# Semaphore bookkeeping: starting counts for the handshake semaphores, and reassignment of the DMA semaphores for clearing and scattering

A Trainium2 kernel in raw Bass, reviewed for correctness before it was run.

## The reference

~~~python
import numpy as np
import jax
import jax.numpy as jnp
def _softmax(x, axis=-1):
    return jax.nn.softmax(x, axis=axis)
def _gelu(x):
    return jax.nn.gelu(x, approximate=True)
def _silu(x):
    return jax.nn.silu(x)
def _sigmoid(x):
    return jax.nn.sigmoid(x)
def _layernorm(x, axis=-1, eps=1e-05):
    m = jnp.mean(x, axis=axis, keepdims=True)
    v = jnp.var(x, axis=axis, keepdims=True)
    return (x - m) / jnp.sqrt(v + eps)
def _scatter_add(tgt, idx, src, axis=0):
    return tgt.at[idx].add(src)
def _segment_sum(src, seg, n):
    return jax.ops.segment_sum(src, seg, n)
kernel_name = 'mk_gnn_ffn_d2_gnn_r32_c839fc'
def setup_inputs(seed: int=0):
    np.random.seed(seed)
    _w = jnp.asarray
    def _rec_inputs():
        import jax
        import jax.numpy as jnp
        _gk = jax.random.key(seed)
        x = -0.0003713 + 1 * jax.random.normal(jax.random.fold_in(_gk, 1), (3125, 256), jnp.float32)
        src = jax.random.randint(jax.random.fold_in(_gk, 2), (50000,), 0, 3125, jnp.int32)
        dst = jax.random.randint(jax.random.fold_in(_gk, 3), (50000,), 0, 3125, jnp.int32)
        _o = jnp.argsort(dst, stable=True)
        src = src[_o]
        dst = dst[_o]
        return (x, src, dst)
    x, src, dst = _rec_inputs()
    def _L0_gnn_setup():
        import jax, jax.numpy as jnp
        import numpy as np
        N_NODES = 50000
        key = jax.random.key(seed)
        k1, k2, k3 = jax.random.split(key, 3)
        x = jax.random.normal(k1, (N_NODES, 256), dtype=jnp.float32)
        edge_index = jax.random.randint(k2, (2, 50000), 0, N_NODES, dtype=jnp.int64)
        W = jax.random.normal(k3, (256, 256), dtype=jnp.float32) / np.sqrt(256.0)
        b = jnp.zeros((256,), dtype=jnp.float32)
        return {'x': x, 'edge_index': edge_index, 'W': W, 'b': b}
    _L0_gnn_all = _L0_gnn_setup()
    _L0_gnn_in = {k: v for k, v in _L0_gnn_all.items() if k in ('W', 'b')}
    del _L0_gnn_all
    def _L0_ffn_setup():
        import jax, jax.numpy as jnp
        import numpy as np
        DIM = 256
        H = 8
        D = 64
        G = 64
        INNER = H * D
        SCALE = D ** (-0.5)
        key = jax.random.key(seed)
        ks = jax.random.split(key, 12)
        B, N = (4, 512)
        x = jax.random.normal(ks[0], (B, N, DIM), dtype=jnp.float32)
        s = lambda fan_in: 1.0 / np.sqrt(fan_in)
        W_fx = jax.random.normal(ks[1], (DIM, INNER), dtype=jnp.float32) * s(DIM)
        b_fx = jnp.zeros((INNER,), dtype=jnp.float32)
        W_x = jax.random.normal(ks[2], (DIM, INNER), dtype=jnp.float32) * s(DIM)
        b_x = jnp.zeros((INNER,), dtype=jnp.float32)
        A = jax.random.normal(ks[3], (G, D), dtype=jnp.float32)
        Q, _ = jnp.linalg.qr(A.T)
        W_slice = Q[:, :G].astype(jnp.float32)
        b_slice = jnp.zeros((G,), dtype=jnp.float32)
        W_q = jax.random.normal(ks[4], (D, D), dtype=jnp.float32) * s(D)
        W_k = jax.random.normal(ks[5], (D, D), dtype=jnp.float32) * s(D)
        W_v = jax.random.normal(ks[6], (D, D), dtype=jnp.float32) * s(D)
        W_out = jax.random.normal(ks[7], (INNER, DIM), dtype=jnp.float32) * s(INNER)
        b_out = jnp.zeros((DIM,), dtype=jnp.float32)
        temperature = jnp.ones((1, H, 1, 1), dtype=jnp.float32) * 0.5
        return {'x': x, 'W_fx': W_fx, 'b_fx': b_fx, 'W_x': W_x, 'b_x': b_x, 'W_slice': W_slice, 'b_slice': b_slice, 'W_q': W_q, 'W_k': W_k, 'W_v': W_v, 'W_out': W_out, 'b_out': b_out, 'temperature': temperature}
    _L0_ffn_all = _L0_ffn_setup()
    _L0_ffn_in = {k: v for k, v in _L0_ffn_all.items() if k in ('W_fx', 'b_fx', 'W_x', 'b_x', 'W_slice', 'b_slice', 'W_q', 'W_k', 'W_v', 'W_out', 'b_out', 'temperature')}
    del _L0_ffn_all
    def _L1_gnn_setup():
        import jax, jax.numpy as jnp
        import numpy as np
        N_NODES = 3125
        F_DIM = 256
        NNZ = 50000
        def _prelu(x, a):
            return jnp.where(x >= 0, x, a * x)
        def _hconv(x, W, b, src, dst, n):
            xt = x @ W
            ones = jnp.ones(src.shape, xt.dtype)
            D = jax.ops.segment_sum(ones, src, num_segments=n)
            B = jax.ops.segment_sum(ones, dst, num_segments=n)
            Dinv = jnp.where(D > 0, 1.0 / D, 0.0)
            Binv = jnp.where(B > 0, 1.0 / B, 0.0)
            m = jax.ops.segment_sum(xt[src], dst, num_segments=n) * Binv[:, None]
            out = jax.ops.segment_sum(m[dst], src, num_segments=n) * Dinv[:, None]
            return out + b
        key = jax.random.key(seed)
        k0, k1, k2, k3 = jax.random.split(key, 4)
        x = jax.random.normal(k0, (N_NODES, F_DIM), dtype=jnp.float32)
        edge_index = jax.random.randint(k1, (2, NNZ), 0, N_NODES, dtype=jnp.int32)
        scale = (2.0 / F_DIM) ** 0.5
        W1 = jax.random.normal(k2, (F_DIM, F_DIM), dtype=jnp.float32) * scale
        W2 = jax.random.normal(k3, (F_DIM, F_DIM), dtype=jnp.float32) * scale
        b1 = jnp.zeros((F_DIM,), jnp.float32)
        b2 = jnp.zeros((F_DIM,), jnp.float32)
        a = jnp.full((1,), 0.25, jnp.float32)
        return {'x': x, 'edge_index': edge_index, 'W1': W1, 'b1': b1, 'W2': W2, 'b2': b2, 'a': a}
    _L1_gnn_all = _L1_gnn_setup()
    _L1_gnn_in = {k: v for k, v in _L1_gnn_all.items() if k in ('W1', 'b1', 'W2', 'b2', 'a')}
    del _L1_gnn_all
    def _L1_ffn_setup():
        import jax, jax.numpy as jnp
        import numpy as np
        B, T, D, H, E = (16, 128, 256, 512, 8)
        key = jax.random.key(seed)
        ks = jax.random.split(key, 5)
        x = jax.random.normal(ks[0], (B, T, D), dtype=jnp.float32)
        gate_w = jax.random.normal(ks[1], (D, E), dtype=jnp.float32) * 0.02
        gate_b = jnp.zeros((E,), dtype=jnp.float32)
        W1 = jax.random.normal(ks[2], (E, D, H), dtype=jnp.float32) * 0.02
        b1 = jnp.zeros((E, H), dtype=jnp.float32)
        W2 = jax.random.normal(ks[3], (E, H, D), dtype=jnp.float32) * 0.02
        b2 = jnp.zeros((E, D), dtype=jnp.float32)
        return {'x': x, 'gate_w': gate_w, 'gate_b': gate_b, 'W1': W1, 'b1': b1, 'W2': W2, 'b2': b2}
    _L1_ffn_all = _L1_ffn_setup()
    _L1_ffn_in = {k: v for k, v in _L1_ffn_all.items() if k in ('gate_w', 'gate_b', 'W1', 'b1', 'W2', 'b2')}
    del _L1_ffn_all
    return {'x': x, 'src': src, 'dst': dst, 'L0_gnn_W': _L0_gnn_in['W'], 'L0_gnn_b': _L0_gnn_in['b'], 'L0_ffn_W_fx': _L0_ffn_in['W_fx'], 'L0_ffn_b_fx': _L0_ffn_in['b_fx'], 'L0_ffn_W_x': _L0_ffn_in['W_x'], 'L0_ffn_b_x': _L0_ffn_in['b_x'], 'L0_ffn_W_slice': _L0_ffn_in['W_slice'], 'L0_ffn_b_slice': _L0_ffn_in['b_slice'], 'L0_ffn_W_q': _L0_ffn_in['W_q'], 'L0_ffn_W_k': _L0_ffn_in['W_k'], 'L0_ffn_W_v': _L0_ffn_in['W_v'], 'L0_ffn_W_out': _L0_ffn_in['W_out'], 'L0_ffn_b_out': _L0_ffn_in['b_out'], 'L0_ffn_temperature': _L0_ffn_in['temperature'], 'L1_gnn_W1': _L1_gnn_in['W1'], 'L1_gnn_b1': _L1_gnn_in['b1'], 'L1_gnn_W2': _L1_gnn_in['W2'], 'L1_gnn_b2': _L1_gnn_in['b2'], 'L1_gnn_a': _L1_gnn_in['a'], 'L1_ffn_gate_w': _L1_ffn_in['gate_w'], 'L1_ffn_gate_b': _L1_ffn_in['gate_b'], 'L1_ffn_W1': _L1_ffn_in['W1'], 'L1_ffn_b1': _L1_ffn_in['b1'], 'L1_ffn_W2': _L1_ffn_in['W2'], 'L1_ffn_b2': _L1_ffn_in['b2']}
def reference(x, src, dst, L0_gnn_W, L0_gnn_b, L0_ffn_W_fx, L0_ffn_b_fx, L0_ffn_W_x, L0_ffn_b_x, L0_ffn_W_slice, L0_ffn_b_slice, L0_ffn_W_q, L0_ffn_W_k, L0_ffn_W_v, L0_ffn_W_out, L0_ffn_b_out, L0_ffn_temperature, L1_gnn_W1, L1_gnn_b1, L1_gnn_W2, L1_gnn_b2, L1_gnn_a, L1_ffn_gate_w, L1_ffn_gate_b, L1_ffn_W1, L1_ffn_b1, L1_ffn_W2, L1_ffn_b2):
    import jax
    import jax.numpy as jnp
    def _L0_gnn_ref(x, edge_index, W, b):
        import jax, jax.numpy as jnp
        import numpy as np
        N_NODES = 50000
        n = x.shape[0]
        self_loops = jnp.arange(n, dtype=edge_index.dtype)
        src = jnp.concatenate([edge_index[0], self_loops])
        dst = jnp.concatenate([edge_index[1], self_loops])
        deg = jax.ops.segment_sum(jnp.ones_like(dst, dtype=x.dtype), dst, num_segments=n)
        dinv = jnp.where(deg > 0, jax.lax.rsqrt(deg), 0.0)
        norm = dinv[src] * dinv[dst]
        xw = x @ W
        msgs = xw[src] * norm[:, None]
        agg = jax.ops.segment_sum(msgs, dst, num_segments=n)
        return jax.nn.relu(agg + b)
    def _L0_ffn_ref(x, W_fx, b_fx, W_x, b_x, W_slice, b_slice, W_q, W_k, W_v, W_out, b_out, temperature):
        import jax, jax.numpy as jnp
        import numpy as np
        DIM = 256
        H = 8
        D = 64
        G = 64
        INNER = H * D
        SCALE = D ** (-0.5)
        B, N, _ = x.shape
        fx_mid = (x @ W_fx + b_fx).reshape(B, N, H, D).transpose(0, 2, 1, 3)
        x_mid = (x @ W_x + b_x).reshape(B, N, H, D).transpose(0, 2, 1, 3)
        temp = jnp.clip(temperature, 0.1, 5.0)
        slice_weights = jax.nn.softmax((x_mid @ W_slice + b_slice) / temp, axis=-1)
        slice_norm = slice_weights.sum(axis=2)
        slice_token = jnp.einsum('bhnc,bhng->bhgc', fx_mid, slice_weights)
        slice_token = slice_token / (slice_norm[..., None] + 1e-05)
        q = slice_token @ W_q
        k = slice_token @ W_k
        v = slice_token @ W_v
        attn = jax.nn.softmax(jnp.einsum('bhgc,bhkc->bhgk', q, k) * SCALE, axis=-1)
        out_slice = jnp.einsum('bhgk,bhkc->bhgc', attn, v)
        out_x = jnp.einsum('bhgc,bhng->bhnc', out_slice, slice_weights)
        out_x = out_x.transpose(0, 2, 1, 3).reshape(B, N, INNER)
        return out_x @ W_out + b_out
    def _L1_gnn_ref(x, edge_index, W1, b1, W2, b2, a):
        import jax, jax.numpy as jnp
        import numpy as np
        N_NODES = 3125
        F_DIM = 256
        NNZ = 50000
        def _prelu(x, a):
            return jnp.where(x >= 0, x, a * x)
        def _hconv(x, W, b, src, dst, n):
            xt = x @ W
            ones = jnp.ones(src.shape, xt.dtype)
            D = jax.ops.segment_sum(ones, src, num_segments=n)
            B = jax.ops.segment_sum(ones, dst, num_segments=n)
            Dinv = jnp.where(D > 0, 1.0 / D, 0.0)
            Binv = jnp.where(B > 0, 1.0 / B, 0.0)
            m = jax.ops.segment_sum(xt[src], dst, num_segments=n) * Binv[:, None]
            out = jax.ops.segment_sum(m[dst], src, num_segments=n) * Dinv[:, None]
            return out + b
        src, dst = (edge_index[0], edge_index[1])
        n = x.shape[0]
        h = _prelu(_hconv(x, W1, b1, src, dst, n), a)
        h = _hconv(h, W2, b2, src, dst, n) + x
        return _prelu(h, a)
    def _L1_ffn_ref(x, gate_w, gate_b, W1, b1, W2, b2):
        import jax, jax.numpy as jnp
        import numpy as np
        B, T, D, H, E = (16, 128, 256, 512, 8)
        Bb, Tt, Dd = x.shape
        Ee = gate_w.shape[1]
        xf = x.reshape(-1, Dd)
        N = xf.shape[0]
        logits = xf @ gate_w + gate_b
        probs = jax.nn.softmax(logits, axis=-1)
        top2_vals, top2_idx = jax.lax.top_k(probs, 2)
        cw = jnp.zeros((N, Ee), dtype=xf.dtype).at[jnp.arange(N)[:, None], top2_idx].add(top2_vals)
        def step(acc, params):
            w1, bb1, w2, bb2, we = params
            h = jax.nn.gelu(xf @ w1 + bb1, approximate=False)
            y = h @ w2 + bb2
            return (acc + we[:, None] * y, None)
        out, _ = jax.lax.scan(step, jnp.zeros_like(xf), (W1, b1, W2, b2, cw.T))
        return out.reshape(Bb, Tt, Dd)
    edge_index = jnp.stack([src, dst])
    x = x + _L0_gnn_ref(_layernorm(x, axis=-1), edge_index, L0_gnn_W, L0_gnn_b)
    x = x + _L0_ffn_ref(_layernorm(x, axis=-1)[None], L0_ffn_W_fx, L0_ffn_b_fx, L0_ffn_W_x, L0_ffn_b_x, L0_ffn_W_slice, L0_ffn_b_slice, L0_ffn_W_q, L0_ffn_W_k, L0_ffn_W_v, L0_ffn_W_out, L0_ffn_b_out, L0_ffn_temperature)[0]
    x = x + _L1_gnn_ref(_layernorm(x, axis=-1), edge_index, L1_gnn_W1, L1_gnn_b1, L1_gnn_W2, L1_gnn_b2, L1_gnn_a)
    x = x + _L1_ffn_ref(_layernorm(x, axis=-1)[None], L1_ffn_gate_w, L1_ffn_gate_b, L1_ffn_W1, L1_ffn_b1, L1_ffn_W2, L1_ffn_b2)[0]
    return x
_drawn_inputs = setup_inputs
def setup_inputs(seed=0):
    import zlib
    import numpy as np
    out = dict(_drawn_inputs(seed))
    spreads = {'L0_gnn_b': (0.0, 0.1),
     'L0_ffn_b_fx': (0.0, 0.1),
     'L0_ffn_b_x': (0.0, 0.8),
     'L0_ffn_b_slice': (0.0, 0.8),
     'L0_ffn_b_out': (0.0, 0.1),
     'L0_ffn_temperature': (0.5, 0.6),
     'L1_gnn_b1': (0.0, 0.1),
     'L1_gnn_b2': (0.0, 0.1),
     'L1_ffn_gate_b': (0.0, 0.8),
     'L1_ffn_b1': (0.0, 0.8),
     'L1_ffn_b2': (0.0, 0.541)}
    factors = {'L0_ffn_W_x': 8.0,
     'L0_ffn_W_slice': 8.0,
     'L0_ffn_W_q': 8.0,
     'L0_ffn_W_k': 8.0,
     'L1_ffn_gate_w': 3.448,
     'L1_ffn_W1': 4.968,
     'L1_ffn_W2': 4.646}
    for name, (base, spread) in spreads.items():
        noise = np.random.default_rng([zlib.crc32(name.encode()), seed]).standard_normal(out[name].shape)
        drawn = base * np.exp(spread * noise) if base else spread * noise
        out[name] = jnp.asarray(drawn.astype(out[name].dtype))
    for name, factor in factors.items():
        out[name] = (out[name] * factor).astype(out[name].dtype)
    return out
~~~

## The kernel before

This version passed the check below.

Parts that the change does not touch are left out, as marked.

~~~python
from contextlib import ExitStack
import numpy as np
import concourse.bass as bass
from concourse import mybir
F32, F16, I32 = mybir.dt.float32, mybir.dt.float16, mybir.dt.int32
ALU, ACT, AX = mybir.AluOpType, mybir.ActivationFunctionType, mybir.AxisListType
P = 128
N, F, E = 3125, 256, 50000
NC = -(-N // P)
NP = NC * P
LAST = N - (NC - 1) * P
KF = F // P
ET = -(-E // P)
PAD_NODE = 4095
H, G, D = 8, 64, 64
INNER = H * D
NPAIR = INNER // P
X, HID = 8, 512
KH = HID // P
TILES = (2 * N + X * (P - 1)) // P
SLOTS = TILES * P
EPS = 1e-5
U = 5
class Tally:
    def __init__(self, nc, ctx, name):
        self.sem = ctx.enter_context(nc.semaphore(name))
# ... lines 27 to 31 left out
class Chain:
    def __init__(self, eng, tally):
        self.eng, self.tally, self.done, self.off = eng, tally, 0, 0
    def __call__(self, ins):
        self.done += 1
        ins.then_inc(self.tally.sem, 1)
        self.eng.wait_ge(self.tally.sem, self.tally.at(self.done + self.off))
    def enter(self, i, per):
        self.kept, self.per = self.done, per
        self.off = i * per
    def leave(self, trips):
        assert self.done - self.kept == self.per, (self.done - self.kept, self.per)
        self.done = self.kept + trips * self.per
        self.off = 0
def build(nc, x, src, dst, g0_w, g0_b, w_fx, b_fx, w_x, b_x, w_slice, b_slice, w_q, w_k, w_v,
# ... lines 47 to 49 left out
    with ctx:
        def sb(name, shape, dt=F32):
            return ctx.enter_context(nc.sbuf_tensor(name, shape, dt))
        def tally(name):
            return Tally(nc, ctx, name)
        def dram(name, shape, dt=F32):
            return nc.dram_tensor(name, shape, dt).ap()
        XR = sb("residual", [P, NC, F])
        Z = sb("normed", [P, NC, F + 4])
        SR = sb("agg_in_out", [P, 2 * NC * F])
        S = SR[:, 0:NC * F].rearrange("p (c f) -> p c f", f=F)
        R = SR[:, NC * F:2 * NC * F].rearrange("p (c f) -> p c f", f=F)
        WT = SR[:, :].rearrange("p (c k) -> p c k", k=INNER)
        BIG = sb("weights", [P, 2 * KH * X * F])
        XB = Z[:, :, :].rearrange("p c f -> p (c f)")[:, 0:X * (HID + F)]
# ... lines 65 to 70 left out
        valid = sb("valid", [P, NC])
        lane = sb("lane", [P, 1])
        ed = sb("edges_int", [P, 2, ET], I32)
        ids = sb("edge_ids", [P, 2, ET])
        deg = sb("degree", [P, 2, NC])
        inv = sb("inverse_degree", [P, 2, NC])
        dinv = sb("dinv", [P, NC])
        stats = sb("stats", [P, NC, 2])
        rstd = sb("rstd", [P, NC])
        bnbuf = sb("bnbuf", [P, NC, 6])
        gw = sb("gnn_w", [P, 3, KF, F])
        bias = sb("bias_rows", [P, 4, F])
        slope = sb("slope", [P, 1])
        tb = sb("tb", [P, 2, F])
        tT = sb("tT", [P, 2, F])
        wk = sb("wk", [P, 2, INNER])
        wn = sb("wn", [P, 2, INNER])
        sm = sb("small", [P, 2, 64])
        sm2 = sb("expert_out", [P, 2, F])
        gix = sb("gix", [P, 4], I32)
        fix = sb("fix", [P, 4])
        ps = [ctx.enter_context(nc.psum_tensor(f"bank{k}", [P, 512], F32)) for k in range(8)]
        agg_in_dram = dram("agg_in_dram", (NP, F))
        agg_out_dram = dram("agg_out_dram", (NP, F))
        xs_dram = dram("slots_in", (SLOTS, F))
        ys_dram = dram("slots_out", (SLOTS, F))
        ld, ld2, st, cst, ch, chp, cha = (tally(n) for n in (
            "loaded", "loaded2", "stored", "constants", "dve_step", "pool_step", "act_step"))
        deg_lo, deg_hi, deg_mm, y_ready = (tally(n) for n in (
            "low_onehots", "high_onehots", "degree_tile_summed", "y_ready"))
        f_idx, f_row, f_eq, f_gx, f_ga, f_mm, f_add, f_put, f_zero = (tally(n) for n in (
            "edge_ids_ready", "ids_in_row", "same_target", "sources_gathered", "sums_gathered",
            "targets_summed", "sums_added", "sums_scattered", "sums_cleared"))
        t_in, t_tr, t_cp, t_mm, t_out = (tally(n) for n in (
            "row_tile_ready", "transposed", "transpose_copied", "product_ready", "product_used"))
        m_tr, m_cp, m_mm, m_out = (tally(n) for n in (
            "slices_transposed", "slices_copied", "second_product", "second_used"))
        n_a, n_b = tally("third_product"), tally("third_used")
        ysem = [tally(f"tile_stored{k}") for k in range(2)]
        gate = tally("pool_gate")
        gs = [tally(f"gathered{k}") for k in range(12)]
        with nc.Block() as block:
            @block.gpsimd
            def _(pool):
                step = Chain(pool, chp)
                pool.memset(ones[:], 1.0)
                pool.memset(zeros[:], 0.0)
                pool.memset(ident[:], 0.0)
                pool.memset(before[:], 1.0)
                pool.memset(after[:], 1.0)
                pool.memset(valid[:], 1.0)
                pool.memset(Z[:, :, F:F + 4], 1.0)
                pool.memset(gix[:], 0)
                pool.iota(iota16[:], [[1, P]], base=0, channel_multiplier=0,
                          allow_small_or_imprecise_dtypes=True)
                step(pool.iota(lane[:], [[0, 1]], base=0, channel_multiplier=1,
                               allow_small_or_imprecise_dtypes=True))
                pool.affine_select(out=ident[:], in_=ident[:], compare_op=ALU.not_equal, fill=1.0,
                                   base=0, pattern=[[-1, P]], channel_multiplier=1)
                pool.affine_select(out=before[:], in_=before[:], compare_op=ALU.is_gt, fill=0.0,
                                   base=0, pattern=[[1, P]], channel_multiplier=-1)
                pool.affine_select(out=after[:], in_=after[:], compare_op=ALU.is_gt, fill=0.0,
                                   base=0, pattern=[[-1, P]], channel_multiplier=1)
                pool.affine_select(out=valid[:, NC - 1:NC], in_=valid[:, NC - 1:NC],
                                   compare_op=ALU.is_gt, fill=0.0, base=LAST,
                                   pattern=[[0, 1]], channel_multiplier=-1).then_inc(cst.sem, 1)
                chp.close(step.done)
            @block.vector
            def _(dve):
                nc.vector.memset(ed[:], PAD_NODE)
                nc.vector.memset(XR[:, NC - 1, :], 0.0).then_inc(cst.sem, 1)
            @block.sync
            def _(sp):
                sp.wait_ge(cst.sem, 2)
                sp.dma_start(XR[:, 0:NC - 1, :],
# ... lines 146 to 150 left out
                                 ).then_inc(ld.sem, 16)
                    sp.dma_start(ed[full:full + 1, k, 0:E - full * ET],
                                 e[full * ET:E].rearrange("(p j) -> p j", p=1)).then_inc(ld.sem, 16)
                for k, w in enumerate((g0_w, g1_w1, g1_w2)):
                    sp.dma_start(gw[:, k, :, :], w.rearrange("(k p) f -> p k f", p=P)).then_inc(ld.sem, 16)
                for k, b in enumerate((g0_b, b_out, g1_b1, g1_b2)):
                    sp.dma_start(bias[:, k, :], b.partition_broadcast(P)).then_inc(ld.sem, 16)
                sp.dma_start(slope[:], g1_a.partition_broadcast(P)).then_inc(ld.sem, 16)
                sp.wait_ge(ld.sem, 16 * 14)
            ld.close(16 * 14)
            cst.close(2)
        EB = 17
        lo = SR[:, 0:2 * ET].rearrange("p (k j) -> p k j", k=2)
        hi = SR[:, 2 * ET:4 * ET].rearrange("p (k j) -> p k j", k=2)
        bits = SR[:, 4 * ET:8 * ET].bitcast(I32).rearrange("p (h k j) -> p h k j", h=2, k=2)
        oh_lo = BIG[:, 0:2 * EB * P // 2].bitcast(F16).rearrange("p (k t n) -> p k t n", k=2, n=P)
        oh_hi = BIG[:, 4096:4096 + EB * NC].bitcast(F16).rearrange("p (k t n) -> p k t n", k=2, n=NC)
        zero16 = zeros[:, 0:256].bitcast(F16)
        trips = ET // EB
        assert trips * EB == ET
        with nc.Block() as block:
            @block.vector
            def _(dve):
                step = Chain(dve, ch)
                nc.vector.tensor_single_scalar(bits[:, 0], ed[:], P - 1, ALU.bitwise_and)
                nc.vector.tensor_copy(ids[:], ed[:])
                step(nc.vector.tensor_single_scalar(bits[:, 1], ed[:], 7, ALU.logical_shift_right))
                nc.vector.tensor_copy(lo, bits[:, 0])
                step(nc.vector.tensor_copy(hi, bits[:, 1]))
                with dve.Fori(0, trips) as i:
                    dve.wait_ge(deg_mm.sem, i)
                    for k in range(2):
                        nc.vector.tensor_tensor(
                            oh_lo[:, k], iota16[:, :].unsqueeze(1).to_broadcast([P, EB, P]),
                            lo[:, k, bass.ds(i * EB, EB)].unsqueeze(2).to_broadcast([P, EB, P]),
                            ALU.is_equal).then_inc(deg_lo.sem, 1)
                        nc.vector.tensor_tensor(
                            oh_hi[:, k], iota16[:, 0:NC].unsqueeze(1).to_broadcast([P, EB, NC]),
                            hi[:, k, bass.ds(i * EB, EB)].unsqueeze(2).to_broadcast([P, EB, NC]),
                            ALU.is_equal).then_inc(deg_hi.sem, 1)
                dve.wait_ge(deg_mm.sem, trips + 1)
                for k in range(2):
                    nc.vector.tensor_copy(deg[:, k, :], ps[k][:, 0:NC])
                step(nc.vector.tensor_scalar(dinv[:], ps[1][:, 0:NC], 1.0, None, ALU.add))
                step(nc.vector.tensor_scalar(inv[:], deg[:], 1.0, None, ALU.max))
                nc.vector.reciprocal(dinv[:], dinv[:])
                step(nc.vector.reciprocal(inv[:], inv[:]))
                step(nc.vector.tensor_scalar(deg[:], deg[:], 1.0, None, ALU.min))
                nc.vector.tensor_tensor(inv[:], inv[:], deg[:], ALU.mult).then_inc(y_ready.sem, 1)
                ch.close(step.done)
            @block.tensor
            def _(pe):
                for k in range(2):
                    nc.tensor.matmul(ps[k][:, 0:NC], zero16[:, 0:P], zero16[:, 0:NC], start=True, stop=False)
                with pe.Fori(0, trips) as i:
                    pe.wait_ge(deg_lo.sem, 2 * i + 2)
                    pe.wait_ge(deg_hi.sem, 2 * i + 2)
                    for k in range(2):
                        for t in range(EB):
                            last = nc.tensor.matmul(ps[k][:, 0:NC], oh_lo[:, k, t, :], oh_hi[:, k, t, :],
                                                    start=False, stop=False)
                    last.then_inc(deg_mm.sem, 1)
                for k in range(2):
                    last = nc.tensor.matmul(ps[k][:, 0:NC], zero16[:, 0:P], zero16[:, 0:NC],
                                            start=False, stop=True)
                last.then_inc(deg_mm.sem, 1)
            @block.scalar
            def _(act):
                act.wait_ge(y_ready.sem, 1)
                nc.scalar.activation(dinv[:], dinv[:], ACT.Sqrt).then_inc(y_ready.sem, 1)
        def row(t3, c):
            return t3[:, bass.ds(c, 1), 0:F].rearrange("p a f -> p (a f)")
        def normalise():
            with nc.Block() as block:
                @block.vector
                def _(dve):
                    step = Chain(dve, ch)
                    with dve.Fori(0, NC) as c:
                        nc.vector.bn_stats(bnbuf[:, bass.ds(c, 1), :].rearrange("p a f -> p (a f)"), row(XR, c)
                                           ).then_inc(t_out.sem, 1)
                    dve.wait_ge(t_out.sem, t_out.at(NC))
                    for c in range(NC):
                        last = nc.vector.bn_aggr(stats[:, c, :], bnbuf[:, c, :])
                    step(last)
                    step(nc.vector.tensor_scalar(rstd[:], stats[:, :, 1], EPS, None, ALU.add))
                    nc.vector.reciprocal(rstd[:], rstd[:]).then_inc(t_in.sem, 1)
                    dve.wait_ge(t_cp.sem, t_cp.at(1))
                    with dve.Fori(0, NC) as c:
# ... lines 239 to 243 left out
                            rstd[:, one], ALU.subtract, ALU.mult)
                    ch.close(step.done)
                @block.scalar
                def _(act):
                    act.wait_ge(t_in.sem, t_in.at(1))
                    nc.scalar.activation(rstd[:], rstd[:], ACT.Sqrt).then_inc(t_cp.sem, 1)
            t_in.close(1)
            t_cp.close(1)
            t_out.close(NC)
        def scaled_copy(dst3, src3, scale):
            with nc.Block() as block:
                @block.vector
                def _(dve):
                    step = Chain(dve, ch)
                    with dve.Fori(0, NC) as c:
                        one = bass.ds(c, 1)
                        nc.vector.tensor_scalar(
                            dst3[:, one, 0:F].rearrange("p a f -> p (a f)"),
                            src3[:, one, 0:F].rearrange("p a f -> p (a f)"),
                            scale[:, one] if scale is not None else 1.0, None, ALU.mult)
                    ch.close(step.done)
        def sum_over_edges(a, b):
            with nc.Block() as block:
                @block.sync
                def _(sp):
                    sp.dma_start(agg_in_dram.rearrange("(c p) f -> p c f", p=P), S).then_inc(st.sem, 16)
                    sp.wait_ge(st.sem, st.at(16))
                @block.gpsimd
                def _(pool):
                    for c in range(NC):
                        pool.dma_start(agg_out_dram[c * P:(c + 1) * P, :], zeros[:, 0:F]).then_inc(f_zero.sem, 16)
                    pool.wait_ge(f_zero.sem, f_zero.at(16 * NC))
            st.close(16)
            f_zero.close(16 * NC)
            with nc.Block() as block:
                @block.vector
                def _(dve):
                    step = Chain(dve, ch)
                    with dve.Fori(0, ET) as j:
                        step.enter(j, 4)
                        one = bass.ds(j, 1)
                        dve.wait_ge(f_put.sem, f_put.at(j * 16))
                        nc.vector.tensor_copy(fix[:, 0:1], ids[:, b, one])
                        nc.vector.tensor_scalar(gix[:, 0:1], ids[:, a, one], float(NP - 1), None, ALU.min)
                        nc.vector.tensor_scalar(gix[:, 1:2], ids[:, b, one], float(NP - 1), None, ALU.min)
                        step(nc.vector.tensor_copy(wk[:, 0, 0:P], ids[:, b, one].to_broadcast([P, P])))
                        dve.sem_inc(f_idx.sem, 1)
                        dve.wait_ge(f_row.sem, f_row.at(j + 1))
                        step(nc.vector.tensor_scalar(wk[:, 0, P:2 * P], ps[0][:, 0:P], fix[:, 0:1], None,
                                                     ALU.is_equal))
                        nc.vector.tensor_tensor(wn[:, 0, 0:P], wk[:, 0, P:2 * P], after[:], ALU.mult
                                                ).then_inc(f_eq.sem, 1)
                        dve.wait_ge(f_eq.sem, f_eq.at(j + 1))
                        step(nc.vector.tensor_reduce(fix[:, 1:2], wn[:, 0, 0:P], AX.X, ALU.add))
                        step(nc.vector.scalar_tensor_tensor(gix[:, 2:3], fix[:, 1:2], float(2 * PAD_NODE),
                                                            fix[:, 0:1], ALU.mult, ALU.add))
                        dve.wait_ge(f_ga.sem, f_ga.at(16 * (j + 1)))
                        dve.wait_ge(f_mm.sem, f_mm.at(j + 1))
                        nc.vector.tensor_tensor(tT[:, 0, :], tb[:, 1, :], ps[1][:, 0:F], ALU.add
                                                ).then_inc(f_add.sem, 1)
                    step.leave(ET)
                    ch.close(step.done)
                @block.tensor
                def _(pe):
                    with pe.Fori(0, ET) as j:
                        pe.wait_ge(f_idx.sem, f_idx.at(j + 1))
                        nc.tensor.matmul(ps[0][:, 0:P], wk[:, 0, 0:P], ident[:], start=True, stop=True
                                         ).then_inc(f_row.sem, 1)
                        pe.wait_ge(f_eq.sem, f_eq.at(j + 1))
                        pe.wait_ge(f_gx.sem, f_gx.at(16 * (j + 1)))
                        nc.tensor.matmul(ps[1][:, 0:F], wk[:, 0, P:2 * P], tb[:, 0, :], start=True, stop=True
                                         ).then_inc(f_mm.sem, 1)
                @block.gpsimd
                def _(pool):
                    limit = pool.to_reg(NP - 1)
                    with pool.Fori(0, ET) as j:
                        pool.wait_ge(f_idx.sem, f_idx.at(j + 1))
                        pool.sem_inc(gate.sem, 1)
                        pool.indirect_dma_start(
                            out=tb[:, 0, :], out_offset=None, in_=agg_in_dram,
                            in_offset=bass.IndirectOffsetOnAxis(ap=gix[:, 0:1], axis=0),
                            bounds_check=limit, oob_is_err=False).then_inc(f_gx.sem, 16)
                        pool.indirect_dma_start(
                            out=tb[:, 1, :], out_offset=None, in_=agg_out_dram,
                            in_offset=bass.IndirectOffsetOnAxis(ap=gix[:, 1:2], axis=0),
                            bounds_check=limit, oob_is_err=False).then_inc(f_ga.sem, 16)
                        pool.wait_ge(f_add.sem, f_add.at(j + 1))
                        pool.sem_inc(gate.sem, 1)
                        pool.indirect_dma_start(
                            out=agg_out_dram, in_=tT[:, 0, :], in_offset=None,
                            out_offset=bass.IndirectOffsetOnAxis(ap=gix[:, 2:3], axis=0),
                            bounds_check=limit, oob_is_err=False).then_inc(f_put.sem, 16)
                    pool.wait_ge(f_put.sem, f_put.at(16 * ET))
            for t, k in ((f_idx, ET), (f_row, ET), (f_eq, ET), (f_mm, ET), (f_add, ET),
                         (f_gx, 16 * ET), (f_ga, 16 * ET), (f_put, 16 * ET)):
                t.close(k)
            with nc.Block() as block:
                @block.sync
                def _(sp):
                    sp.dma_start(R, agg_out_dram.rearrange("(c p) f -> p c f", p=P)).then_inc(ld.sem, 16)
                    sp.wait_ge(ld.sem, ld.at(16))
            ld.close(16)
        def early(j):
            return -1 if j else 0
        def graph_product(kw, prepare, steps_in, consume, steps_out):
            with nc.Block() as block:
                @block.vector
                def _(dve):
                    step = Chain(dve, ch)
                    per = U * (steps_in + steps_out)
                    with dve.Fori(0, NC // U) as i:
                        step.enter(i, per)
                        for j in range(U):
                            n = i * U + j
                            dve.wait_ge(t_tr.sem, t_tr.at(n + early(j)))
                            prepare(dve, step, n, tb[:, j % 2, :])
                            dve.sem_inc(t_in.sem, 1)
# ... lines 361 to 366 left out
                def _(act):
                    with act.Fori(0, NC // U) as i:
                        for j in range(U):
                            n = i * U + j
                            act.wait_ge(t_tr.sem, t_tr.at(n + 1))
                            act.wait_ge(t_mm.sem, t_mm.at(n + early(j)))
                            nc.scalar.copy(tT[:, j % 2, :], ps[j % 2][:, 0:F]).then_inc(t_cp.sem, 1)
                @block.tensor
                def _(pe):
                    with pe.Fori(0, NC // U) as i:
                        for j in range(U):
                            n = i * U + j
                            pe.wait_ge(t_in.sem, t_in.at(n + 1))
                            pe.wait_ge(t_cp.sem, t_cp.at(n + early(j)))
                            for k in range(KF):
                                last = nc.tensor.transpose(ps[j % 2][:, k * P:(k + 1) * P],
                                                           tb[:, j % 2, k * P:(k + 1) * P], ident[:])
                            last.then_inc(t_tr.sem, 1)
                            pe.wait_ge(t_cp.sem, t_cp.at(n + 1))
                            pe.wait_ge(t_out.sem, t_out.at(n + early(j)))
                            for k in range(KF):
                                last = nc.tensor.matmul(ps[2 + j % 2][:, 0:F], tT[:, j % 2, k * P:(k + 1) * P],
# ... lines 389 to 437 left out
        with nc.Block() as block:
            @block.tensor
            def _(pe):
                for t in range(NPAIR):
                    for k in range(KF):
                        last = nc.tensor.transpose(ps[t % 2][:, (2 * (t // 2) + k) * P:(2 * (t // 2) + k + 1) * P],
                                                   wx[:, k, t * P:(t + 1) * P], ident[:])
                last.then_inc(t_tr.sem, 1)
                pe.wait_ge(t_cp.sem, t_cp.at(1))
                for k in range(KF):
# ... lines 448 to 761 left out
        with nc.Block() as block:
            @block.sync
            def _(sp):
# ... lines 765 to 770 left out
                for t in range(TILES):
                    sp.dma_start(xs_dram[t * P:(t + 1) * P, :], zeros[:, 0:F]).then_inc(st.sem, 16)
                sp.wait_ge(st.sem, st.at(16 * TILES))
                sp.wait_ge(ld.sem, ld.at(16 * (KF + KH)))
# ... lines 775 to 782 left out
        with nc.Block() as block:
            @block.vector
            def _(dve):
                step = Chain(dve, ch)
                with dve.Fori(0, NC // U) as i:
                    step.enter(i, U)
                    for j in range(U):
                        n = i * U + j
                        dve.wait_ge(t_tr.sem, t_tr.at(n + early(j)))
                        nc.vector.tensor_copy(tb[:, j % 2, :], row(Z, n)).then_inc(t_in.sem, 1)
                        dve.wait_ge(t_mm.sem, t_mm.at(n + 1))
                        step(nc.vector.tensor_tensor(lg[:, bass.ds(n, 1), :].rearrange("p a e -> p (a e)"),
# ... lines 795 to 799 left out
            def _(act):
                with act.Fori(0, NC // U) as i:
                    for j in range(U):
                        n = i * U + j
                        act.wait_ge(t_tr.sem, t_tr.at(n + 1))
                        act.wait_ge(t_mm.sem, t_mm.at(n + early(j)))
                        nc.scalar.copy(tT[:, j % 2, :], ps[j % 2][:, 0:F]).then_inc(t_cp.sem, 1)
            @block.tensor
            def _(pe):
                with pe.Fori(0, NC // U) as i:
                    for j in range(U):
                        n = i * U + j
                        pe.wait_ge(t_in.sem, t_in.at(n + 1))
                        pe.wait_ge(t_cp.sem, t_cp.at(n + early(j)))
                        for k in range(KF):
                            last = nc.tensor.transpose(ps[j % 2][:, k * P:(k + 1) * P],
                                                       tb[:, j % 2, k * P:(k + 1) * P], ident[:])
                        last.then_inc(t_tr.sem, 1)
                        pe.wait_ge(t_cp.sem, t_cp.at(n + 1))
                        pe.wait_ge(t_out.sem, t_out.at(n + early(j)))
                        for k in range(KF):
                            last = nc.tensor.matmul(ps[2 + j % 2][:, 0:X], tT[:, j % 2, k * P:(k + 1) * P],
# ... lines 822 to 828 left out
        with nc.Block() as block:
# ... lines 830 to 874 left out
                step(nc.vector.tensor_tensor(slot, rank, cum.rearrange("p (e c) -> p c e", e=X), ALU.add))
                step(nc.vector.tensor_tensor(slot, slot, basee.unsqueeze(1).to_broadcast([P, NC, X]), ALU.add))
                for k, one in enumerate((one1, one2)):
                    step(nc.vector.tensor_tensor(tmp, slot, one, ALU.mult))
                    step(nc.vector.tensor_reduce(slots_f[:, k, :], tmp, AX.X, ALU.add))
                step(nc.vector.tensor_scalar(mx, valid[:], -float(4 * SLOTS), float(4 * SLOTS), ALU.mult, ALU.add))
                for k in range(2):
                    step(nc.vector.tensor_tensor(slots_f[:, k, :], slots_f[:, k, :], mx, ALU.add))
                step(nc.vector.tensor_copy(slots_i, slots_f))
                ch.close(step.done)
            @block.scalar
            def _(act):
                act.wait_ge(t_in.sem, t_in.at(1))
                nc.scalar.activation(prob, lg, ACT.Exp).then_inc(t_cp.sem, 1)
            @block.tensor
            def _(pe):
                pe.wait_ge(t_in.sem, t_in.at(2))
                nc.tensor.matmul(ps[0][:, 0:NC * X], before[:], pick.rearrange("p c e -> p (c e)"), start=True, stop=True)
                nc.tensor.matmul(ps[1][:, 0:NC * X], ones[:], pick.rearrange("p c e -> p (c e)"), start=True, stop=True
                                 ).then_inc(t_mm.sem, 1)
        for t, k in ((t_in, 2), (t_cp, 1), (t_mm, 1)):
            t.close(k)
        with nc.Block() as block:
            @block.gpsimd
            def _(pool):
                for c in range(NC):
                    for k in range(2):
                        pool.indirect_dma_start(
                            out=xs_dram, in_=Z[:, c, 0:F], in_offset=None,
                            out_offset=bass.IndirectOffsetOnAxis(ap=slots_i[:, k, c:c + 1], axis=0),
                            bounds_check=SLOTS - 1, oob_is_err=False).then_inc(f_put.sem, 16)
                pool.wait_ge(f_put.sem, f_put.at(16 * 2 * NC))
        f_put.close(16 * 2 * NC)
        with nc.Block() as block:
            @block.sync
            def _(sp):
                sp.dma_start(b1.rearrange("p e n -> p (e n)"), e_b1.rearrange("e n -> (e n)").partition_broadcast(P)).then_inc(ld.sem, 16)
                sp.dma_start(b2.rearrange("p e n -> p (e n)"), e_b2.rearrange("e n -> (e n)").partition_broadcast(P)).then_inc(ld.sem, 16)
                sp.wait_ge(ld.sem, ld.at(32))
        ld.close(32)
        UT = 2
        assert TILES % UT == 0
        hT = wk
        with nc.Block() as block:
            @block.sync
            def _(sp):
                with sp.Fori(0, TILES // UT) as i:
                    for j in range(UT):
                        n = i * UT + j
                        if j == 0:
                            sp.wait_ge(t_tr.sem, t_tr.at(n))
                        else:
                            sp.wait_ge(t_tr.sem, t_tr.at(n - 1))
                        sp.dma_start(tb[:, j, :], xs_dram[bass.ds(n * P, P), :]).then_inc((ld, ld2)[j].sem, 16)
            @block.tensor
            def _(pe):
                with pe.Fori(0, TILES // UT) as i:
                    for j in range(UT):
                        n = i * UT + j
                        pe.wait_ge((ld, ld2)[j].sem, (ld, ld2)[j].at(16 * i + 16))
                        pe.wait_ge(m_cp.sem, m_cp.at(n - j))
                        expert = pe.value_load(tile_i[0:1, bass.ds(n, 1)], min_val=0, max_val=X - 1)
                        for k in range(KF):
                            last = nc.tensor.transpose(ps[j][:, k * P:(k + 1) * P], tb[:, j, k * P:(k + 1) * P], ident[:])
                        last.then_inc(t_tr.sem, 1)
                        pe.wait_ge(t_cp.sem, t_cp.at(n + 1))
                        pe.wait_ge(t_out.sem, t_out.at(n - j))
                        for k in range(KF):
                            last = nc.tensor.matmul(ps[2 + j][:, :], tT[:, j, k * P:(k + 1) * P],
                                                    w1[:, k, bass.ds(expert, 1), :].rearrange("p a n -> p (a n)"),
                                                    start=(k == 0), stop=(k == KF - 1))
                        last.then_inc(t_mm.sem, 1)
                        pe.wait_ge(m_mm.sem, m_mm.at(n + 1))
                        for k in range(KH):
                            last = nc.tensor.transpose(ps[j][:, k * P:(k + 1) * P], wn[:, j, k * P:(k + 1) * P], ident[:])
                        last.then_inc(m_tr.sem, 1)
                        pe.wait_ge(m_cp.sem, m_cp.at(n + 1))
                        pe.wait_ge(n_b.sem, n_b.at(n - j))
                        for k in range(KH):
                            last = nc.tensor.matmul(ps[4 + j][:, 0:F], hT[:, j, k * P:(k + 1) * P],
                                                    w2[:, k, bass.ds(expert, 1), :].rearrange("p a n -> p (a n)"),
                                                    start=(k == 0), stop=(k == KH - 1))
                        last.then_inc(n_a.sem, 1)
            @block.vector
            def _(dve):
                with dve.Fori(0, TILES // UT) as i:
                    for j in range(UT):
                        n = i * UT + j
                        expert = dve.value_load(tile_i[0:1, bass.ds(n, 1)], min_val=0, max_val=X - 1)
                        dve.wait_ge(t_mm.sem, t_mm.at(n + 1))
                        dve.wait_ge(m_tr.sem, m_tr.at(n - j))
                        nc.vector.tensor_tensor(wn[:, j, :], ps[2 + j][:, :],
                                                b1[:, bass.ds(expert, 1), :].rearrange("p a n -> p (a n)"), ALU.add
                                                ).then_inc(t_out.sem, 1)
                        dve.wait_ge(m_tr.sem, m_tr.at(n + 1))
                        dve.wait_ge(n_a.sem, n_a.at(n - j))
                        nc.vector.tensor_copy(hT[:, j, :], ps[j][:, :]).then_inc(m_cp.sem, 1)
                        dve.wait_ge(n_a.sem, n_a.at(n + 1))
                        dve.wait_ge(ysem[j].sem, ysem[j].at(16 * i))
                        nc.vector.tensor_tensor(sm2[:, j, :], ps[4 + j][:, 0:F],
                                                b2[:, bass.ds(expert, 1), :].rearrange("p a n -> p (a n)"), ALU.add
                                                ).then_inc(n_b.sem, 1)
            @block.scalar
            def _(act):
                with act.Fori(0, TILES // UT) as i:
                    for j in range(UT):
                        n = i * UT + j
                        act.wait_ge(t_tr.sem, t_tr.at(n + 1))
                        act.wait_ge(t_mm.sem, t_mm.at(n - j))
                        nc.scalar.copy(tT[:, j, :], ps[j][:, 0:F]).then_inc(t_cp.sem, 1)
                        act.wait_ge(t_out.sem, t_out.at(n + 1))
                        nc.scalar.activation(wn[:, j, :], wn[:, j, :], ACT.Gelu).then_inc(m_mm.sem, 1)
            @block.gpsimd
            def _(pool):
                with pool.Fori(0, TILES // UT) as i:
                    for j in range(UT):
                        n = i * UT + j
                        pool.wait_ge(n_b.sem, n_b.at(n + 1))
                        pool.dma_start(ys_dram[bass.ds(n * P, P), :], sm2[:, j, :]).then_inc(ysem[j].sem, 16)
                for j in range(UT):
                    pool.wait_ge(ysem[j].sem, ysem[j].at(16 * (TILES // UT)))
        for t in (t_tr, t_cp, t_mm, t_out, m_mm, m_tr, m_cp, n_a, n_b):
            t.close(TILES)
# ... lines 998 to 1000 left out
        NB = 12
        with nc.Block() as block:
            @block.gpsimd
            def _(pool):
                pool.memset(oc, 0.0).then_inc(chp.sem, 1)
                pool.wait_ge(chp.sem, chp.at(1))
                for c in range(NC):
                    if c >= NB:
                        pool.wait_ge(t_out.sem, t_out.at(c - NB + 1))
                    for k in range(2):
                        pool.indirect_dma_start(
                            out=oc4[:, c % NB, k, :], out_offset=None, in_=ys_dram,
                            in_offset=bass.IndirectOffsetOnAxis(ap=slots_i[:, k, c:c + 1], axis=0),
                            bounds_check=SLOTS - 1, oob_is_err=False).then_inc(gs[c % NB].sem, 16)
            @block.vector
            def _(dve):
# ... lines 1017 to 1026 left out
            def _(sp):
                sp.wait_ge(t_out.sem, t_out.at(NC))
                sp.dma_start(out[0:(NC - 1) * P, :].rearrange("(c p) f -> p c f", p=P), XR[:, 0:NC - 1, :]).then_inc(st.sem, 16)
                sp.dma_start(out[(NC - 1) * P:N, :], XR[0:LAST, NC - 1, :]).then_inc(st.sem, 16)
                sp.wait_ge(st.sem, st.at(32))
_INS = ['x', 'src', 'dst', 'L0_gnn_W', 'L0_gnn_b', 'L0_ffn_W_fx', 'L0_ffn_b_fx', 'L0_ffn_W_x', 'L0_ffn_b_x',
# ... lines 1033 to 1035 left out
def kernel(**inputs):
# ... lines 1037 to 1040 left out
    for name in _INS:
        a = np.ascontiguousarray(inputs[name])
        arrays[f"in_{name}"] = a
        args.append(nc.dram_tensor(f"in_{name}", a.shape, mybir.dt.from_np(a.dtype), kind="ExternalInput").ap())
    args.append(nc.dram_tensor("out_0", (N, F), F32, kind="ExternalOutput").ap())
# ... lines 1046 to 1049 left out
~~~

## The change

Several double-buffered loops wait on their first trip for a semaphore's starting count, which is zero on first use. This version gives twelve compute handshake semaphores a starting count of one, raised by the Pool engine in the setup block and matched by `t.close(1)` in the Python tallies. The clearing DMAs of `sum_over_edges` now count on `f_put`, and the expert scatter counts on the two `ysem` semaphores, so those loops also start from a nonzero base. The separate `f_zero` semaphore is dropped.

~~~diff
--- before.py
+++ after.py
@@ -97,22 +97,27 @@
         ld, ld2, st, cst, ch, chp, cha = (tally(n) for n in (
             "loaded", "loaded2", "stored", "constants", "dve_step", "pool_step", "act_step"))
         deg_lo, deg_hi, deg_mm, y_ready = (tally(n) for n in (
             "low_onehots", "high_onehots", "degree_tile_summed", "y_ready"))
-        f_idx, f_row, f_eq, f_gx, f_ga, f_mm, f_add, f_put, f_zero = (tally(n) for n in (
+        f_idx, f_row, f_eq, f_gx, f_ga, f_mm, f_add, f_put = (tally(n) for n in (
             "edge_ids_ready", "ids_in_row", "same_target", "sources_gathered", "sums_gathered",
-            "targets_summed", "sums_added", "sums_scattered", "sums_cleared"))
+            "targets_summed", "sums_added", "sums_scattered"))
         t_in, t_tr, t_cp, t_mm, t_out = (tally(n) for n in (
             "row_tile_ready", "transposed", "transpose_copied", "product_ready", "product_used"))
         m_tr, m_cp, m_mm, m_out = (tally(n) for n in (
             "slices_transposed", "slices_copied", "second_product", "second_used"))
         n_a, n_b = tally("third_product"), tally("third_used")
         ysem = [tally(f"tile_stored{k}") for k in range(2)]
         gate = tally("pool_gate")
         gs = [tally(f"gathered{k}") for k in range(12)]
+        primed = (deg_mm, t_in, t_tr, t_cp, t_mm, t_out, m_tr, m_cp, m_mm, m_out, n_a, n_b)
+        for t in primed:
+            t.close(1)
         with nc.Block() as block:
             @block.gpsimd
             def _(pool):
+                for t in primed:
+                    pool.sem_inc(t.sem, 1)
                 step = Chain(pool, chp)
                 pool.memset(ones[:], 1.0)
                 pool.memset(zeros[:], 0.0)
                 pool.memset(ident[:], 0.0)
@@ -177,9 +182,9 @@
                 step(nc.vector.tensor_single_scalar(bits[:, 1], ed[:], 7, ALU.logical_shift_right))
                 nc.vector.tensor_copy(lo, bits[:, 0])
                 step(nc.vector.tensor_copy(hi, bits[:, 1]))
                 with dve.Fori(0, trips) as i:
-                    dve.wait_ge(deg_mm.sem, i)
+                    dve.wait_ge(deg_mm.sem, deg_mm.at(i))
                     for k in range(2):
                         nc.vector.tensor_tensor(
                             oh_lo[:, k], iota16[:, :].unsqueeze(1).to_broadcast([P, EB, P]),
                             lo[:, k, bass.ds(i * EB, EB)].unsqueeze(2).to_broadcast([P, EB, P]),
@@ -187,9 +192,9 @@
                         nc.vector.tensor_tensor(
                             oh_hi[:, k], iota16[:, 0:NC].unsqueeze(1).to_broadcast([P, EB, NC]),
                             hi[:, k, bass.ds(i * EB, EB)].unsqueeze(2).to_broadcast([P, EB, NC]),
                             ALU.is_equal).then_inc(deg_hi.sem, 1)
-                dve.wait_ge(deg_mm.sem, trips + 1)
+                dve.wait_ge(deg_mm.sem, deg_mm.at(trips + 1))
                 for k in range(2):
                     nc.vector.tensor_copy(deg[:, k, :], ps[k][:, 0:NC])
                 step(nc.vector.tensor_scalar(dinv[:], ps[1][:, 0:NC], 1.0, None, ALU.add))
                 step(nc.vector.tensor_scalar(inv[:], deg[:], 1.0, None, ALU.max))
@@ -270,12 +275,12 @@
                     sp.wait_ge(st.sem, st.at(16))
                 @block.gpsimd
                 def _(pool):
                     for c in range(NC):
-                        pool.dma_start(agg_out_dram[c * P:(c + 1) * P, :], zeros[:, 0:F]).then_inc(f_zero.sem, 16)
-                    pool.wait_ge(f_zero.sem, f_zero.at(16 * NC))
+                        pool.dma_start(agg_out_dram[c * P:(c + 1) * P, :], zeros[:, 0:F]).then_inc(f_put.sem, 16)
+                    pool.wait_ge(f_put.sem, f_put.at(16 * NC))
             st.close(16)
-            f_zero.close(16 * NC)
+            f_put.close(16 * NC)
             with nc.Block() as block:
                 @block.vector
                 def _(dve):
                     step = Chain(dve, ch)
@@ -901,11 +906,13 @@
                     for k in range(2):
                         pool.indirect_dma_start(
                             out=xs_dram, in_=Z[:, c, 0:F], in_offset=None,
                             out_offset=bass.IndirectOffsetOnAxis(ap=slots_i[:, k, c:c + 1], axis=0),
-                            bounds_check=SLOTS - 1, oob_is_err=False).then_inc(f_put.sem, 16)
-                pool.wait_ge(f_put.sem, f_put.at(16 * 2 * NC))
-        f_put.close(16 * 2 * NC)
+                            bounds_check=SLOTS - 1, oob_is_err=False).then_inc(ysem[k].sem, 16)
+                for k in range(2):
+                    pool.wait_ge(ysem[k].sem, ysem[k].at(16 * NC))
+        for t in ysem:
+            t.close(16 * NC)
         with nc.Block() as block:
             @block.sync
             def _(sp):
                 sp.dma_start(b1.rearrange("p e n -> p (e n)"), e_b1.rearrange("e n -> (e n)").partition_broadcast(P)).then_inc(ld.sem, 16)
~~~

## The check

The check is the build for the chip, then a run in the instruction-level simulator with its race detector on. The run must end, and the outputs must be finite and agree with the reference within bounds. The ways it can end:

A. it passes
B. a data race: two accesses to the same memory (SBUF, PSUM or DRAM) that nothing orders, a PSUM bank conflict among them
C. a semaphore race: a wait that different increments can meet, or an increment or clear that is not ordered with a wait and can change what the wait sees
D. deadlock or hang: instructions wait on each other for ever, whether the build finds the cycle, the simulator stops, or the run times out
E. NaN or inf turns up in an output or on the way
F. wrong values: finite, but they differ from the reference by more than the check allows
G. a read of memory that was never written or still holds another tile's data, or an access out of bounds
H. the build refuses the kernel: no space, an operand or instruction that the hardware rules do not allow, or a check of the builder such as low-precision accumulation
I. the chip stops the program with an error

## The review, before the run

The change moves no data and alters no arithmetic. What can break is counting and ordering on semaphores. The bodies of `at` and `close` are left out. Their use implies a running base that `at` adds and `close` advances.

**Primed semaphores.** `for t in primed: t.close(1)` runs before any block is traced, so every later `.at(n)` on a primed semaphore counts that one in: n + 1 until its next close. The matching increments are `pool.sem_inc(t.sem, 1)`, once for each of the twelve, first in the Pool stream of the setup block.
- No engine waits on a primed semaphore in that block; SP waits only on `cst` and `ld`.
- The block end orders the increments before any later wait. The passing version relied on the same boundary when a later block waited on a base left by an earlier one.
- Increments from more than one engine on one semaphore already occur: Pool and DVE on `cst`, DVE and ACT on `y_ready`.
- None of the twelve is seen carrying a DMA increment, so multiples of 16 are not disturbed.

**`deg_mm`.** This semaphore had raw waits, and both are converted.
- In the loop, `deg_mm.at(i)` is 1 + i. Trip 0 passes on the primed one, and trip i needs i increments from PE.
- After the loop, `deg_mm.at(trips + 1)` is 25 with trips = 23. PE gives 23 in the loop and 1 after it, plus 1 primed, which is 25.
- `deg_lo`, `deg_hi` and `y_ready` keep raw waits and are not primed, so they stay consistent.

**Other primed users.** `normalise`, `graph_product`, the gate block, the expert loop and the final gather use `.at` wherever they are visible. For j = 0 in the expert loop, `t_tr.at(n)` at n = 0 is the base, which the earlier increments have met. A raw wait in an omitted block, on `m_out` for instance, would be one short. The visible style argues against it.

**`f_put` in `sum_over_edges`.** Pool issues 25 clears of 16 and waits for `f_put.at(16 * NC)`, which is 400, the full sum, so no partial completion can meet it. `f_put.close(16 * NC)` then moves the base.
- In the edge loop DVE waits for `f_put.at(j * 16)`. Trip 0 is met by the clears, already complete, and later trips need j scatters.
- Only one scatter is in flight: Pool needs `f_add` of the next trip, which needs DVE past this wait.
- Pool's last wait is base + 16 × 391 and the close is the same.

**`ysem` in the expert scatter.** Each k gets 25 scatters, 400 counts. Pool waits for both totals before the block ends, and `t.close(16 * NC)` follows. All 50 scatters remain covered before `xs_dram` is read.
- In the expert loop, `ysem[j].at(16 * i)` starts at 400. The last wait, `ysem[j].at(16 * (TILES // UT))`, is 400 + 16 × 28 = 848, assuming no earlier use.
- `f_put` is no longer closed after this scatter, matching the removed increments.

**Memory.** SBUF tiles, PSUM banks and DRAM buffers keep their writers, readers and ordering edges. `zeros` is written in the setup block. No shape, dtype or index changes, so numerics are as before.

**Least trusted place.** The total on `f_put`. The reference implies five edge sums: one in the first graph layer and four in the second. Before, that gave 5 × 6256 + 800 = 32080. Now it is 5 × 6656 = 33280, which crosses 32767 in the last call. If the builder or simulator held semaphore values in signed 16 bits, the last call would be refused or hang. Nothing shown states such a limit, and the waits are ordinary immediates or register sums.

A smaller doubt is mixing plain and indirect Pool DMAs on one semaphore. Completed waits separate the two kinds each time, so it looks safe.

Chances: A 82%, B 1%, C 5%, D 5%, E 0.5%, F 1.5%, G 0.5%, H 4%, I 0.5%.

Forecast: A.

## The result

The version passed the check.

## Which parts matter

Each of these was run through the same check:

- the change without its part at lines 181 to 181 (from `dve.wait_ge(deg_mm.sem, i)`) of the kernel before: failed with a data race ("RaceCondition: Single-core race (core 0) / WRITE(weights) without proper synchronization with prior op WRITE(weights) which is DVE instruction #8, but this WRITE is only synchronized with DVE instructions through #7. / Prior Instruction I-133 : DVE TensorTensor out=[dt.float16@weights_set:[[32768, 128], [1, 2176]]] in=[dt.float16@iota16_set:[[128, 128], [0, 17], [1, 128]], dt.float32@agg_in_out_set:R[DVE_tmp_138][[12800, 128], [1, 17], [0, 128]]] op=AluOpType.is_equal  update:S[low_onehots]++1")
- the change without its part at lines 191 to 191 (from `dve.wait_ge(deg_mm.sem, trips + 1)`) of the kernel before: failed with a data race ("PsumBankConflict: PSUM bank conflict (core 0): DVE READ(bank0) and the earlier PE WRITE(bank0) both use PSUM bank 0, partitions 0-31, and nothing orders them: the earlier instruction is PE instruction #785 and engine DVE is only synchronized with PE instructions through #784. Two engines may not access one 2048-byte PSUM bank within the same 32-partition quadrant at the same time, reads included and whether or not their bytes overlap (here partitions 0-127 on PE and 0-127 on DVE): the bank is one single-ported RAM per partition and the hardware does not ")

## Why

The pass depends on each primed semaphore's starting count of one being known to every wait on it. `t.close(1)` runs before any block is traced, and Pool raises each semaphore once with `pool.sem_inc(t.sem, 1)` in the setup block. Every wait on a primed semaphore must therefore count that one, as the waits through `at` do. The two runs with a part left out test exactly that, both on `deg_mm`, whose waits had been raw numbers.

**The loop wait.** `dve.wait_ge(deg_mm.sem, deg_mm.at(i))` asks for 1 + i. Trip 0 passes on the primed one, and trip 1 needs PE's first increment.
- Left as `dve.wait_ge(deg_mm.sem, i)`, trip 1 asks for 1, which priming already supplies. DVE may then rewrite `oh_lo` before PE has finished with it.
- The run failed with a race between two DVE writes of `weights`. The prior write is DVE instruction #8, and synchronisation reached only #7.
- DVE issues two memsets in setup and five instructions before the loop. If the numbering counts compute instructions from one, #8 is the first `oh_lo` write of trip 0.
- The path from that write to the next trip's write runs through PE: `pe.wait_ge(deg_lo.sem, 2 * i + 2)`, then the matmuls, then `last.then_inc(deg_mm.sem, 1)`. Sharing an engine did not count as order.

**The wait after the loop.** With trips = 391 // 17 = 23, `deg_mm.at(trips + 1)` is 25: one primed, 23 from the loop, one from the closing matmuls.
- Left as `trips + 1`, it asks for 24, and the last loop trip meets it.
- PE issues 2 opening matmuls and 23 × 34 = 782 in the loop, 784 in all. Instruction #785 is the first closing matmul into `ps[0]`.
- The tool names that pair: DVE's read of bank 0 against PE #785, synchronised only through #784.
- The closing matmuls multiply zeros, so their products change no sum. The fault is access to the bank, which the Trainium skill's PSUM page forbids whether or not values differ.

**`f_put`.** The 25 clears add 400, Pool waits for all of them, and `f_put.close(16 * NC)` moves the base. DVE's `f_put.at(j * 16)` then needs j real scatters. Without that close, raw counts up to 400 would already be met in the first call, so DVE could pass the wait for j up to 25 with the last scatter not known to be done (not run).

**`ysem`.** Each of the two takes 25 scatters, 400 counts, and is closed by the same. The expert loop's `ysem[j].at(16 * i)` then runs from 400. Without that close, early trips could overwrite `sm2[:, j, :]` while its store is in flight (not run).

**Priming itself.** Suppose the close stayed and the Pool increments were dropped (not run). In code order DVE waits for `deg_mm` at 1 and only then writes the one-hots that raise `deg_lo`. PE waits for `deg_lo` at 2 and only then raises `deg_mm`. DVE would wait for PE and PE for DVE.

The evidence does not settle which of the other primed semaphores has waits as delicate as these. The passing run covers them only as a whole. The calls to `sum_over_edges` are left out, so the total on `f_put` is an inference from the reference.

## On a chip

The Trainium skill's DMA page says that a DMA's data has landed only at the full count, and that its semaphore must be zero at first DMA use; the shown waits on `f_put` and `ysem` follow that, both starting at zero. Nothing shown says how large a semaphore value the chip holds, so the inferred 33280 on `f_put` is left open by a simulator pass.

## The review in hindsight

The forecast was right, and the step that decided it was the arithmetic on `deg_mm`: 1 + i in the loop and 25 = 23 + 1 + 1 after it. The two runs confirm that both conversions are needed.

The review gave least trust to the size of the total on `f_put`, and itself said that nothing shown states such a limit. If the inferred total is right, the passing run met no such limit in the build or simulator. The place that the runs show to be sensitive is the pair of raw waits. The review checked the converted values but did not work out what the unconverted ones would have let through: trip 1 rewriting the one-hots, and DVE reading bank 0 during PE's closing matmul. It did say that a raw wait left in an omitted block "would be one short", which is the right mechanism.

## What to carry to other kernels

When a semaphore is given a nonzero starting count, find every wait whose count leaves that start out, a loop index as well as a literal number, and recount it. With a starting count of one, such a wait passes one increment early, and in the two runs above that gave a data race in one place and a PSUM bank conflict in the other. Count the last increment separately: a final wait that is one short can be met by the loop while one more instruction still uses the bank. Two writes by one engine may be ordered only through another engine's handshake, so losing that wait loses the order.
